# A change to a kernel

A Trainium2 kernel in Tile for eight cores. Each change is traced through the code before it is run; then its result is given, and at the end why.

## The inputs

From the reference program:

~~~python
kernel_name = 'mk_perceiver_d1_seqx_r2_eb7e4a'
~~~

The reference program's inputs, by name, type and shape, before any split over the cores:

~~~text
x: bfloat16 [8, 64, 512]
ctx_1024: bfloat16 [8, 1601, 512]
L0_xattn_Wq: bfloat16 [512, 512]
L0_xattn_bq: bfloat16 [512]
L0_xattn_Wkv: bfloat16 [512, 1024]
L0_xattn_bkv: bfloat16 [1024]
L0_xattn_Wproj: bfloat16 [512, 512]
L0_xattn_bproj: bfloat16 [512]
L0_attn_WQ: bfloat16 [16, 512, 64]
L0_attn_WK: bfloat16 [16, 512, 64]
L0_attn_WV_down: bfloat16 [16, 512, 64]
L0_attn_WV_up: bfloat16 [16, 64, 512]
L0_ffn_Wg: bfloat16 [512, 8]
L0_ffn_bg: bfloat16 [8]
L0_ffn_W1: bfloat16 [8, 512, 2048]
L0_ffn_b1: bfloat16 [8, 2048]
L0_ffn_W2: bfloat16 [8, 2048, 512]
L0_ffn_b2: bfloat16 [8, 512]
~~~

## The kernel

This version passes the check below.

~~~python
from concourse import mybir
import concourse.bass as bass
BF = mybir.dt.bfloat16
F32 = mybir.dt.float32
I32 = mybir.dt.int32
ALU = mybir.AluOpType
ACT = mybir.ActivationFunctionType
AX = mybir.AxisListType
GROUPS = [list(range(8))]
RANKS = ("core_a", "core_b", "hbm")
FMIN = -3.4028234663852886e38
LN_EXP_SET = 6
DEN_LO, DEN_HI = 1e-30, 1e35
def input_shard_spec():
    return {
        "x": (RANKS, None, None),
        "ctx_1024": (RANKS, None, None),
        "L0_ffn_W1": (RANKS, None, None),
        "L0_ffn_W2": (RANKS, None, None),
        "L0_ffn_b1": (RANKS, None),
        "L0_ffn_b2": (RANKS, None),
    }
def kernel(tc, ins, outs):
    nc = tc.nc
    V, S, G, T, SP = nc.vector, nc.scalar, nc.gpsimd, nc.tensor, nc.sync
    KG = [(1536, 1, 65), (0, 4, 128), (512, 4, 128), (1024, 4, 128)]
    with (
        tc.tile_pool(name="one", bufs=1) as one,
        tc.tile_pool(name="work", bufs=2) as work,
        tc.tile_pool(name="ps_a", bufs=2, space=bass.MemoryType.PSUM) as psa,
        tc.tile_pool(name="ps_b", bufs=2, space=bass.MemoryType.PSUM) as psb,
        tc.tile_pool(name="ps_c", bufs=2, space=bass.MemoryType.PSUM) as psc,
        tc.tile_pool(name="ps_d", bufs=1, space=bass.MemoryType.PSUM) as psd,
    ):
        def sb(name, shape, dt=BF):
            return one.tile(shape, dt, name=name)
        def wk_(name, shape, dt=BF):
            return work.tile(shape, dt, name=name, bufs=2 if name == "cT" else 1)
        def pa(shape, dt=F32):
            return psa.tile(shape, dt, name="pa")
        def pb(shape, dt=F32):
            return psb.tile(shape, dt, name="pb")
        def pc(shape, dt=F32):
            return psc.tile(shape, dt, name="pc")
        def row(ap):
            return ap.rearrange("(o c) -> o c", o=1)
        S.add_instruction(mybir.InstLoadActFuncSet(name=nc.get_next_instruction_name(), act_func_set_id=LN_EXP_SET, engine=mybir.EngineType.Activation, ins=[], outs=[]))
        ctx = ins["ctx_1024"][0]
        Wkv = ins["L0_xattn_Wkv"].rearrange("(k p) c -> p k c", p=128)
        ctx_sb = [sb(f"ctx{g}", [kw, nt, 512]) for g, (_, nt, kw) in enumerate(KG)]
        def load_ctx(g):
            r0, nt, kw = KG[g]
            SP.dma_start(out=ctx_sb[g][:], in_=ctx[r0:r0 + nt * kw, :].rearrange("(p t) d -> p t d", t=nt))
        wk = sb("wk", [128, 4, 512])
        wv = sb("wv", [128, 4, 512])
        wq = sb("wq", [128, 4, 512])
        bq = sb("bq", [1, 512])
        x_sb = sb("x_sb", [64, 512])
        bpj = sb("bpj", [64, 512])
        load_ctx(0)
        SP.dma_start(out=x_sb[:], in_=ins["x"][0])
        load_ctx(1)
        for h in range(2):
            SP.dma_start(out=wk[:, :, 256 * h:256 * h + 256], in_=Wkv[:, :, 256 * h:256 * h + 256])
        SP.dma_start(out=wq[:], in_=ins["L0_xattn_Wq"].rearrange("(k p) c -> p k c", p=128))
        SP.dma_start(out=bq[:], in_=row(ins["L0_xattn_bq"]))
        SP.dma_start(out=wv[:], in_=Wkv[:, :, 512:1024])
        load_ctx(2)
        load_ctx(3)
        wp = sb("wp", [128, 4, 512])
        SP.dma_start(out=wp[:], in_=ins["L0_xattn_Wproj"].rearrange("(k p) c -> p k c", p=128))
        SP.dma_start(out=bpj[:], in_=row(ins["L0_xattn_bproj"]).to_broadcast([64, 512]))
        bvT = sb("bvT", [128, 4])
        SP.dma_start(out=bvT[:], in_=ins["L0_xattn_bkv"][512:1024].rearrange("(k p) -> p k", p=128))
        def headw(name, key):
            t = one.tile([128, 4, 16, 64], BF, name=name, tag=name)
            for k in range(4):
                SP.dma_start(out=t[:, k], in_=ins[key].rearrange("n (k p) d -> k p n d", k=4)[k])
            return t
        wU = sb("wU", [128, 8, 512])
        SP.dma_start(out=wU[:], in_=ins["L0_attn_WV_up"].rearrange("(q h) d e -> (h d) q e", h=2))
        wK = headw("wK", "L0_attn_WK")
        wQ = headw("wQ", "L0_attn_WQ")
        wD = headw("wD", "L0_attn_WV_down")
        wg = sb("wg", [128, 4, 8])
        SP.dma_start(out=wg[:], in_=ins["L0_ffn_Wg"].rearrange("(k p) e -> p k e", k=4))
        bg = sb("bg", [64, 8])
        SP.dma_start(out=bg[:], in_=row(ins["L0_ffn_bg"]).to_broadcast([64, 8]))
        w1 = sb("w1", [128, 4, 2048])
        SP.dma_start(out=w1[:], in_=ins["L0_ffn_W1"][0].rearrange("(k p) h -> p k h", k=4))
        b1 = sb("b1", [128, 16])
        SP.dma_start(out=b1[:], in_=ins["L0_ffn_b1"][0].rearrange("(p k) -> p k", k=16))
        b2 = sb("b2", [1, 512])
        SP.dma_start(out=b2[:], in_=ins["L0_ffn_b2"][:, :])
        w2 = sb("w2", [128, 16, 512])
        SP.dma_start(out=w2[:], in_=ins["L0_ffn_W2"][0].rearrange("(p k) c -> p k c", k=16))
        ident = sb("ident", [128, 128])
        G.memset(ident[:], 0.0)
        G.affine_select(out=ident[:], in_=ident[:], compare_op=ALU.not_equal, fill=1.0, base=0, pattern=[[-1, 128]], channel_multiplier=1)
        qb = sb("qb", [128, 4, 256])
        V.memset(qb[:], 0.0)
        ones1 = sb("ones1", [1, 128])
        G.memset(ones1[:], 1.0)
        eps = sb("eps", [128, 1], F32)
        G.memset(eps[:], 1e-5)
        va = []
        for g, (_, nt, kw) in enumerate(KG):
            t = sb(f"va{g}", [kw, nt, 16, 33])
            G.memset(t[:, :, :, 32:33], 1.0)
            va.append(t)
        def ln_stats(src, n, tag):
            st = sb(tag + "_st", [n, 6], F32)
            V.bn_stats(out=st[:], in_=src)
            mv = sb(tag + "_mv", [n, 2], F32)
            V.bn_aggr(out=mv[:], in_=st[:])
            return mv
        def rsqrt(out, src, bias=0.0):
            n = src.shape[0]
            S.activation(out, src, ACT.Ln, bias=eps[0:n])
            S.activation(out, out, ACT.Exp, scale=-0.5, bias=bias)
        mv1 = ln_stats(x_sb[:], 64, "ln1")
        r1 = sb("r1", [64, 1], F32)
        rsqrt(r1[:], mv1[:, 1:2])
        xn1 = sb("xn1", [64, 512])
        V.tensor_scalar(out=xn1[:], in0=x_sb[:], scalar1=mv1[:, 0:1], scalar2=r1[:], op0=ALU.subtract, op1=ALU.mult)
        xn1T = sb("xn1T", [128, 4, 64])
        def q_proj():
            xps = pa([128, 4, 64], BF)
            for k in range(4):
                T.transpose(xps[:, k, :], xn1[:, k * 128:(k + 1) * 128], ident[0:64, 0:64])
            V.tensor_copy(xn1T[:], xps[:])
            qps = pb([128, 4, 64])
            for m in range(4):
                for k in range(4):
                    T.matmul(qps[:, m, :], wq[:, k, m * 128:(m + 1) * 128], xn1T[:, k, :], start=(m == 0 and k == 0), stop=False, skip_group_check=True)
                T.matmul(qps[:, m, :], bq[:, m * 128:(m + 1) * 128], ones1[:, 0:64], start=False, stop=True, skip_group_check=True)
            for j in range(4):
                V.tensor_copy(qb[32 * j:32 * j + 32, :, 64 * j:64 * j + 64], qps[32 * j:32 * j + 32])
        scale = 32 ** -0.5
        kT = [sb(f"kT{g}", [128, 4, nt * kw]) for g, (_, nt, kw) in enumerate(KG)]
        av = psd.tile([128, 2, 512], F32, name="av")
        def scores(g, t, negmax=None):
            _, nt, kw = KG[g]
            pt = work.tile([128, 8, 2, 64], BF, name="pt", bufs=3)
            for hf in range(2):
                ps = pc([128, 512])
                for i in range(2):
                    m = hf * 2 + i
                    T.matmul(ps[0:kw, i * 256:(i + 1) * 256], kT[g][:, m, t * kw:(t + 1) * kw], qb[:, m, :],
                             start=(i == 0), stop=True, skip_group_check=True)
                if negmax is not None:
                    sel, mT = negmax
                    for i in range(4):
                        T.matmul(ps[0:kw, i * 128:(i + 1) * 128], sel[:, hf * 4 + i, 0:kw], mT[:], start=False, stop=True, skip_group_check=True)
                S.activation(pt[0:kw, :, hf, :], ps[0:kw].rearrange("p (q n) -> p q n", n=64), ACT.Exp, scale=scale)
            return pt
        def attend(g, t, pt, first, last):
            kw = KG[g][2]
            for pr in range(8):
                b, q = pr // 4, pr % 4
                T.matmul(av[:, b, q * 66:q * 66 + 66], pt[0:kw, pr].rearrange("p h n -> p (h n)"), va[g][0:kw, t, pr::8, :],
                         start=(first and q == 0), stop=last, skip_group_check=True)
        pending = []
        for g, (_, nt, kw) in enumerate(KG):
            c = ctx_sb[g]
            cT = wk_("cT", [128, 4, 4, 128])
            for t in range(nt):
                ps = pa([128, 4, 128], BF)
                for k in range(4):
                    T.transpose(ps[:, k, 0:kw], c[:, t, k * 128:(k + 1) * 128], ident[0:kw, 0:kw])
                V.tensor_copy(cT[:, :, t, 0:kw], ps[:, :, 0:kw])
            n = nt * kw
            for m in range(4):
                ps = pb([128, 512])
                for k in range(4):
                    rhs = cT[:, k, :, :].rearrange("p t c -> p (t c)")[:, 0:n]
                    T.matmul(ps[:, 0:n], wk[:, k, m * 128:(m + 1) * 128], rhs, start=(k == 0), stop=(k == 3))
                (V.tensor_copy if m % 2 == 0 else S.copy)(kT[g][:, m, :], ps[:, 0:n])
            if g == 0:
                q_proj()
            for t in range(nt):
                ps = pb([128, 512])
                for k in range(4):
                    T.matmul(ps[0:kw, :], cT[:, k, t, 0:kw], wv[:, k, :], start=(k == 0), stop=(k == 3))
                V.tensor_copy(va[g][:, t, :, 0:32], ps[0:kw].rearrange("p (h d) -> p h d", d=32))
                pending.append((g, t, scores(g, t)))
                if len(pending) > 1:
                    pg, ptt, ppt = pending.pop(0)
                    attend(pg, ptt, ppt, pg == 0, False)
        pg, ptt, ppt = pending.pop(0)
        attend(pg, ptt, ppt, False, True)
        ln8 = sb("ln8", [128, 1], F32)
        G.memset(ln8[:], -2.0794415416798357)
        identf = sb("identf", [128, 128], F32)
        G.tensor_copy(identf[:], ident[:])
        mean1 = sb("mean1", [128, 128])
        G.memset(mean1[:], 1.0 / 512)
        blk = sb("blk", [128, 128])
        G.memset(blk[:], 0.0)
        G.memset(blk[0:64, 0:64], 1.0)
        G.memset(blk[64:128, 64:128], 1.0)
        blkf = sb("blkf", [128, 2], F32)
        G.tensor_copy(blkf[:], blk[:, 63:65])
        eye = sb("eye", [128, 64])
        maskT = sb("maskT", [128, 8, 64])
        G.memset(eye[:], 0.0)
        G.memset(maskT[:], 0.0)
        for h in range(2):
            hs = slice(64 * h, 64 * h + 64)
            G.affine_select(out=eye[hs], in_=eye[hs], compare_op=ALU.not_equal, fill=1.0, base=0, pattern=[[1, 64]], channel_multiplier=-1)
            G.affine_select(out=maskT[hs], in_=maskT[hs], compare_op=ALU.is_ge, fill=-1e30, base=0, pattern=[[0, 8], [-1, 64]], channel_multiplier=1)
        qk = sb("qk", [128, 8, 128])
        G.memset(qk[:], 0.0)
        iota8 = sb("iota8", [64, 8], F32)
        G.iota(iota8[:], pattern=[[1, 8]], base=0, channel_multiplier=0, allow_small_or_imprecise_dtypes=True)
        def centre(w, n, tag, by=1.0):
            rm = sb(tag + "_rm", [128, n], F32)
            rmb = sb(tag + "_rmb", [128, n])
            for k in range(n):
                jk = wk_("cjunk", [128, 512])
                S.activation(jk[:], w[:, k, :], ACT.Identity, accum_out=rm[:, k:k + 1])
            V.tensor_scalar(out=rm[:], in0=rm[:], scalar1=1.0 / 512, scalar2=None, op0=ALU.mult)
            V.tensor_scalar(out=rmb[:], in0=rm[:], scalar1=by, scalar2=None, op0=ALU.mult)
            for k in range(n):
                if by == 1.0:
                    G.tensor_scalar(out=w[:, k, :], in0=w[:, k, :], scalar1=rm[:, k:k + 1], scalar2=None, op0=ALU.subtract)
                else:
                    G.tensor_scalar(out=w[:, k, :], in0=w[:, k, :], scalar1=rm[:, k:k + 1], scalar2=by, op0=ALU.subtract, op1=ALU.mult)
            return w, rmb
        wpc, wpm = centre(wp, 4, "wp")
        wUc, wUm = centre(wU, 8, "wU", 1.0 / 16)
        xb = sb("xb", [64, 512], F32)
        G.tensor_tensor(out=xb[:], in0=x_sb[:], in1=bpj[:], op=ALU.add)
        mvb = ln_stats(xb[:], 64, "xb")
        V.tensor_scalar(out=xb[:], in0=xb[:], scalar1=mvb[:, 0:1], scalar2=None, op0=ALU.subtract)
        bw = pa([128, 8])
        for m in range(4):
            for k in range(4):
                T.matmul(bw[:, m:m + 1], wpc[:, k, m * 128:(m + 1) * 128], bvT[:, k:k + 1], start=(m == 0 and k == 0), stop=True, skip_group_check=True)
        bws = sb("bws", [128, 4], F32)
        V.tensor_copy(bws[:], bw[:, 0:4])
        xrp = pa([128, 4, 64])
        for m in range(4):
            T.transpose(xrp[:, m, :], xb[:, m * 128:(m + 1) * 128], identf[0:64, 0:64])
        xrT = sb("xrT", [128, 4, 64], F32)
        V.tensor_tensor(out=xrT[:], in0=xrp[:], in1=bws[:].unsqueeze(2).to_broadcast([128, 4, 64]), op=ALU.add)
        B4 = [128, 4, 64]
        B8 = [128, 8, 64]
        rec = sb("rec", [128, 8], F32)
        aoT = sb("aoT", [128, 2, 128])
        x1T = sb("x1T", B4, F32)
        x2T = sb("x2T", B4, F32)
        xn3T = sb("xn3T", B4)
        vd = sb("vd", B8)
        def bc(ap, n):
            return ap.unsqueeze(1).to_broadcast([ap.shape[0], n, ap.shape[1]])
        def cross_out():
            ao = wk_("ao", [128, 8, 32])
            avv = av[:, :, 0:264].rearrange("p b (q c) -> p b q c", q=4)
            for h in range(2):
                hs = slice(64 * h, 64 * h + 64)
                V.reciprocal(rec[hs].rearrange("p (b q) -> p b q", b=2), avv[hs, :, :, 33 * h + 32])
                V.tensor_tensor(out=ao[hs].rearrange("p (b q) d -> p b q d", b=2), in0=avv[hs, :, :, 33 * h:33 * h + 32],
                                in1=rec[hs].rearrange("p (b q) -> p b q", b=2).unsqueeze(3).to_broadcast([64, 2, 4, 32]), op=ALU.mult)
            aops = pa([128, 2, 128], BF)
            for b in range(2):
                T.transpose(aops[:, b, :], ao[:, 4 * b:4 * b + 4, :].rearrange("p q d -> p (q d)"), ident[:])
            V.tensor_copy(aoT[:, 0], aops[:, 0])
            S.copy(aoT[:, 1], aops[:, 1])
            prj = pb(B4)
            for i, (b, h) in enumerate([(0, 0), (0, 1), (1, 0), (1, 1)]):
                for m in range(4):
                    T.matmul(prj[:, m, :], wpc[:, 2 * h + b, m * 128:(m + 1) * 128], aoT[:, b, 64 * h:64 * h + 64],
                             start=(i == 0 and m == 0), stop=(i == 3), skip_group_check=True)
            x1b = wk_("x1b", B4)
            V.tensor_tensor(out=x1b[:], in0=prj[:], in1=xrT[:], op=ALU.add)
            V.tensor_tensor(out=x1T[:], in0=prj[:], in1=xrT[:], op=ALU.add)
            return x1b
        def rstd_cols(xbf, tag):
            sq = wk_(tag + "sq", B4)
            S.activation(sq[:], xbf, ACT.Square)
            vps = pa([128, 64])
            for k in range(4):
                T.matmul(vps[:], mean1[:], sq[:, k, :], start=(k == 0), stop=(k == 3))
            r = wk_(tag + "r", [128, 64], F32)
            rsqrt(r[:], vps[:])
            return r, sq
        def headproj(w, x1b, pool):
            ps = pool(B8)
            for pr in range(8):
                for k in range(4):
                    T.matmul(ps[:, pr, :], w[:, k, 2 * pr:2 * pr + 2, :].rearrange("p n d -> p (n d)"), x1b[:, k, :],
                             start=(pr == 0 and k == 0), stop=(k == 3), skip_group_check=True)
            return ps
        def finish(x1b, r2, dn):
            dl = pb(B4)
            for pr in range(8):
                for m in range(4):
                    T.matmul(dl[:, m, :], wUc[:, pr, m * 128:(m + 1) * 128], vd[:, pr, :], start=(pr == 0 and m == 0), stop=(pr == 7), skip_group_check=True)
            x2b = wk_("x2b", B4)
            V.tensor_tensor(out=x2b[:], in0=dl[:], in1=dn[:], op=ALU.add)
            V.tensor_tensor(out=x2T[:], in0=dl[:], in1=dn[:], op=ALU.add)
            r3, _ = rstd_cols(x2b[:], "c")
            V.tensor_tensor(out=xn3T[:], in0=x2T[:], in1=bc(r3[:], 4), op=ALU.mult)
        def resid(r2):
            rp = wk_("rp", [128, 64], F32)
            G.tensor_scalar(out=rp[:], in0=r2[:], scalar1=1.0, scalar2=None, op0=ALU.add)
            dn = wk_("dn", B4, F32)
            G.tensor_tensor(out=dn[:], in0=x1T[:], in1=bc(rp[:], 4), op=ALU.mult)
            return dn
        x1b = cross_out()
        sT = pc(B8)
        T.matmul(sT[:].rearrange("p a b -> p (a b)"), ident[:], maskT[:].rearrange("p a b -> p (a b)"), start=True, stop=True, skip_group_check=True)
        kps = headproj(wK, x1b, pb)
        r2, sq2 = rstd_cols(x1b[:], "b")
        vr = pa([128, 4])
        for h in range(2):
            for k in range(4):
                T.matmul(vr[64 * h:64 * h + 64, 0:1], sq2[:, k, :], mean1[:, 0:1], start=(k == 0), stop=(k == 3))
        rq = sb("rq", [128, 1], F32)
        rsqrt(rq[:], vr[:, 0:1], ln8[:])
        kS = sb("kS", B8)
        V.tensor_tensor(out=kS[:], in0=kps[:], in1=bc(r2[:], 8), op=ALU.mult)
        qps = headproj(wQ, x1b, pb)
        V.tensor_copy(qk[0:64, :, 0:64], qps[0:64])
        S.copy(qk[64:128, :, 64:128], qps[64:128])
        kq = sb("kq", B8, F32)
        V.tensor_tensor(out=kq[:], in0=qps[:], in1=kS[:], op=ALU.mult)
        dps = headproj(wD, x1b, pb)
        dT = sb("dT", B8)
        V.tensor_tensor(out=dT[:], in0=dps[:], in1=bc(r2[:], 8), op=ALU.mult)
        for pr in range(8):
            T.matmul(sT[:, pr, :], qk[:, pr, :], kS[:, pr, :], start=False, stop=True, skip_group_check=True)
        dg = pa([128, 4, 2])
        for i in range(4):
            T.matmul(dg[:, i, :], kq[:, 2 * i:2 * i + 2, :].rearrange("p a b -> p (a b)"), blkf[:], start=(i == 0), stop=True, skip_group_check=True)
        dge = sb("dge", [128, 8], F32)
        S.activation(dge[:], dg[:].rearrange("p a b -> p (a b)"), ACT.Exp, scale=rq[:])
        dn = resid(r2)
        ex = sb("ex", B8)
        S.activation(ex[:], sT[:], ACT.Exp, scale=rq[:])
        exf = ex[:].rearrange("p a b -> p (a b)")
        d2 = pa([128, 4, 2])
        for i in range(4):
            T.matmul(d2[:, i, :], exf[:, i * 128:(i + 1) * 128], blk[:, 63:65], start=(i == 0), stop=True, skip_group_check=True)
        rr = sb("rr", [128, 8], F32)
        V.reciprocal(rr[:], d2[:].rearrange("p a b -> p (a b)"))
        rrb = sb("rrb", [128, 8])
        V.tensor_tensor(out=rrb[:], in0=rr[:], in1=dge[:], op=ALU.mult)
        nps = pc(B8)
        for i in range(4):
            for h in range(2):
                T.matmul(nps[64 * h:64 * h + 64].rearrange("p a b -> p (a b)")[:, i * 128:(i + 1) * 128], rrb[:, 2 * i + h:2 * i + h + 1].to_broadcast([128, 64]), ident[:],
                         start=(i == 0), stop=True, skip_group_check=True)
        V.tensor_tensor(out=vd[:], in0=nps[:], in1=dT[:], op=ALU.mult)
        junk = sb("junk", B8)
        zc = sb("zc", [128, 1], F32)
        V.tensor_scalar(out=junk[:], in0=sT[:], scalar1=0.0, scalar2=0.0, op0=ALU.is_equal, op1=ALU.add, accum_out=zc[:])
        bad = sb("bad", [128, 3, 8], F32)
        V.tensor_scalar(out=bad[:, 0], in0=d2[:].rearrange("p a b -> p (a b)"), scalar1=DEN_LO, scalar2=None, op0=ALU.is_ge)
        V.scalar_tensor_tensor(out=bad[:, 0], in0=d2[:].rearrange("p a b -> p (a b)"), scalar=DEN_HI, in1=bad[:, 0], op0=ALU.is_le, op1=ALU.mult)
        V.tensor_scalar(out=bad[:, 1], in0=rec[:], scalar1=1.0 / DEN_HI, scalar2=None, op0=ALU.is_ge)
        V.scalar_tensor_tensor(out=bad[:, 1], in0=rec[:], scalar=1.0 / DEN_LO, in1=bad[:, 1], op0=ALU.is_le, op1=ALU.mult)
        V.tensor_scalar(out=bad[:, 2], in0=bad[:, 0], scalar1=zc[:], scalar2=None, op0=ALU.is_gt)
        V.tensor_tensor(out=bad[:, 1], in0=bad[:, 1], in1=bad[:, 2], op=ALU.min)
        okm = sb("okm", [128, 1], F32)
        V.tensor_reduce(out=okm[:], in_=bad[:, 1], axis=AX.X, op=ALU.min)
        okb = sb("okb", [128, 1])
        V.tensor_copy(okb[:], okm[:])
        fps = pa([1, 1])
        T.matmul(fps[:], okb[:], blk[:, 0:1], start=True, stop=False)
        T.matmul(fps[:], okb[:], blk[:, 64:65], start=False, stop=True)
        flag = sb("flag", [1, 1], I32)
        V.tensor_scalar(out=flag[:], in0=fps[:], scalar1=127.5, scalar2=None, op0=ALU.is_lt)
        finish(x1b, r2, dn)
        fv = nc.values_load(flag[0:1, 0:1], min_val=0, max_val=1)
        with tc.If(fv != 0):
            mx = wk_("mx", [128, 8], F32)
            mg = wk_("mg", [128, 8, 4], F32)
            for g, (_, nt, kw) in enumerate(KG):
                for p in range(8):
                    ps = pb([128, 512])
                    m, i = p // 2, p % 2
                    T.matmul(ps[:, 0:nt * kw], qb[:, m, i * 128:(i + 1) * 128], kT[g][:, m, :], start=True, stop=True)
                    V.tensor_reduce(out=mg[:, p, g:g + 1], in_=ps[:, 0:nt * kw], axis=AX.X, op=ALU.max)
            V.tensor_reduce(out=mx[:], in_=mg[:], axis=AX.X, op=ALU.max)
            mps = pa([8, 128])
            T.transpose(mps[:], mx[:], identf[:])
            mT = wk_("mT", [8, 128])
            V.tensor_scalar(out=mT[:], in0=mps[:], scalar1=-1.0, scalar2=None, op0=ALU.mult)
            sel = wk_("sel", [8, 8, 128])
            V.tensor_copy(sel[:], ident[0:8, 0:8].unsqueeze(2).to_broadcast([8, 8, 128]))
            tiles = [(g, t) for g, (_, nt, _) in enumerate(KG) for t in range(nt)]
            for i, (g, t) in enumerate(tiles):
                attend(g, t, scores(g, t, (sel, mT)), i == 0, i == len(tiles) - 1)
            x1c = cross_out()
            s2, _ = rstd_cols(x1c[:], "e")
            G.memset(qk[:], 0.0)
            kps = headproj(wK, x1c, pb)
            for h in range(2):
                hs = slice(64 * h, 64 * h + 64)
                V.tensor_tensor(out=qk[hs, :, 64 * h:64 * h + 64], in0=kps[hs], in1=bc(s2[hs], 8), op=ALU.mult)
            qps = headproj(wQ, x1c, pb)
            qT = wk_("qT", B8)
            V.tensor_tensor(out=qT[:], in0=qps[:], in1=bc(s2[:], 8), op=ALU.mult)
            sc = pc(B8)
            for pr in range(8):
                T.matmul(sc[:, pr, :], qk[:, pr, :], qT[:, pr, :], start=(pr == 0), stop=True, skip_group_check=True)
            dps = headproj(wD, x1c, pb)
            dTe = wk_("dTe", B8)
            V.tensor_tensor(out=dTe[:], in0=dps[:], in1=bc(s2[:], 8), op=ALU.mult)
            tri = wk_("tri", B8, F32)
            V.tensor_copy(tri[:], sc[:])
            for h in range(2):
                hs = slice(64 * h, 64 * h + 64)
                G.affine_select(out=tri[hs], in_=tri[hs], compare_op=ALU.is_ge, fill=0.0, base=0, pattern=[[0, 8], [1, 64]], channel_multiplier=-1)
            zz = wk_("zz", B8, F32)
            V.tensor_scalar(out=zz[:], in0=tri[:], scalar1=0.0, scalar2=FMIN, op0=ALU.is_equal, op1=ALU.mult)
            V.tensor_tensor(out=tri[:], in0=tri[:], in1=zz[:], op=ALU.add)
            mz = wk_("mz", [128, 8], F32)
            V.tensor_reduce(out=mz[:], in_=tri[:], axis=AX.X, op=ALU.max)
            V.tensor_tensor(out=tri[:], in0=tri[:], in1=mz[:].unsqueeze(2).to_broadcast(B8), op=ALU.subtract)
            S.activation(tri[:], tri[:], ACT.Exp, scale=0.125)
            V.tensor_reduce(out=mz[:], in_=tri[:], axis=AX.X, op=ALU.add)
            V.reciprocal(mz[:], mz[:])
            V.tensor_tensor(out=tri[:], in0=tri[:], in1=bc(eye[:], 8), op=ALU.mult)
            rr = wk_("rr", B8)
            V.tensor_tensor(out=rr[:], in0=tri[:], in1=mz[:].unsqueeze(2).to_broadcast(B8), op=ALU.mult)
            aps = pc(B8)
            T.matmul(aps[:].rearrange("p a b -> p (a b)"), blk[:], rr[:].rearrange("p a b -> p (a b)"), start=True, stop=True)
            V.tensor_tensor(out=vd[:], in0=aps[:], in1=dTe[:], op=ALU.mult)
            finish(x1c, s2, resid(s2))
        every = sb("every", [128, 8, 4, 64])
        with tc.collective(replica_groups=GROUPS, shared_outs=[every[:]], sems=1) as cc:
            inc = cc.remote_dma_broadcast_einops(every[:], xn3T[:], remote_sem=cc.sems[0], repeat="R p k t -> S p R k t")
            cc.wait_inc(cc.sems[0], inc, acquire=[every[:]])
        lps = pa([64, 8])
        for k in range(4):
            T.matmul(lps[:], xn3T[:, k, :], wg[:, k, :], start=(k == 0), stop=(k == 3))
        lg = sb("lg", [64, 8], F32)
        V.tensor_tensor(out=lg[:], in0=lps[:], in1=bg[:], op=ALU.add)
        m8 = sb("m8", [64, 8], F32)
        V.max(out=m8[:], in_=lg[:])
        i8 = sb("i8", [64, 8], mybir.dt.uint32)
        V.max_index(out=i8[:], in_max=m8[:], in_values=lg[:])
        if8 = sb("if8", [64, 8], F32)
        V.tensor_copy(if8[:], i8[:])
        V.tensor_scalar(out=lg[:], in0=lg[:], scalar1=m8[:, 0:1], scalar2=None, op0=ALU.subtract)
        ge = sb("ge", [64, 8], F32)
        zs = sb("zs", [64, 1], F32)
        S.activation(ge[:], lg[:], ACT.Exp, accum_out=zs[:])
        V.reciprocal(zs[:], zs[:])
        mk = sb("mk", [64, 8], F32)
        V.tensor_scalar(out=mk[:], in0=iota8[:], scalar1=if8[:, 0:1], scalar2=None, op0=ALU.is_equal)
        V.scalar_tensor_tensor(out=mk[:], in0=iota8[:], scalar=if8[:, 1:2], in1=mk[:], op0=ALU.is_equal, op1=ALU.add)
        gs = sb("gs", [64, 1], F32)
        V.tensor_scalar(out=ge[:], in0=ge[:], scalar1=zs[:], scalar2=None, op0=ALU.mult)
        V.tensor_tensor(out=ge[:], in0=ge[:], in1=mk[:], op=ALU.mult)
        V.tensor_reduce(out=gs[:], in_=ge[:], axis=AX.X, op=ALU.add)
        V.tensor_scalar(out=gs[:], in0=gs[:], scalar1=1e-12, scalar2=None, op0=ALU.max)
        V.reciprocal(gs[:], gs[:])
        gate = sb("gate", [64, 8, 1], F32)
        V.tensor_scalar(out=gate[:, :, 0], in0=ge[:], scalar1=gs[:], scalar2=None, op0=ALU.mult)
        gcol = sb("gcol", [128, 4, 1], F32)
        with tc.collective(replica_groups=GROUPS, shared_outs=[gcol[:]], sems=1) as cc:
            inc = cc.remote_dma_broadcast_einops(gcol[:], gate[:], remote_sem=cc.sems[0], rearrange="R (t p) S c -> S (R p) t c", sizes={"t": 4, "p": 16})
            cc.wait_inc(cc.sems[0], inc, acquire=[gcol[:]])
        mups = pa([64, 4])
        i = 0
        for b in range(2):
            for h in range(2):
                T.matmul(mups[:, 0:1], aoT[:, b, 64 * h:64 * h + 64], wpm[:, 2 * h + b:2 * h + b + 1], start=(i == 0), stop=False)
                i += 1
        for pr in range(8):
            T.matmul(mups[:, 0:1], vd[:, pr, :], wUm[:, pr:pr + 1], start=False, stop=(pr == 7))
        bvm = pa([64, 4])
        for k in range(4):
            T.matmul(bvm[:, 0:1], bvT[:, k:k + 1].to_broadcast([128, 64]), wpm[:, k:k + 1], start=(k == 0), stop=(k == 3))
        mu = sb("mu", [64, 1], F32)
        V.tensor_tensor(out=mu[:], in0=mups[:, 0:1], in1=mvb[:, 0:1], op=ALU.add)
        V.tensor_tensor(out=mu[:], in0=bvm[:, 0:1], in1=mu[:], op=ALU.add)
        xp = pa([64, 4, 128])
        for m in range(4):
            T.transpose(xp[:, m, :], x2T[:, m, :], identf[:])
        x2n = sb("x2n", [64, 512], F32)
        V.tensor_scalar(out=x2n[:], in0=xp[:].rearrange("p a b -> p (a b)"), scalar1=mu[:], scalar2=None, op0=ALU.add)
        hT = sb("hT", [128, 16, 4, 8, 16])
        for m in range(16):
            ps = pb([128, 512])
            for k in range(4):
                T.matmul(ps[:], w1[:, k, m::16], every[:, :, k, :], start=(k == 0), stop=(k == 3))
            S.activation(hT[:, m].rearrange("p t s q -> p s t q"), ps[:].rearrange("p (s t q) -> p s t q", s=8, t=4), ACT.Gelu, bias=b1[:, m:m + 1])
        yy = sb("yy", [128, 4, 512])
        z = sb("z", [64, 512])
        fo = sb("fo", [64, 512])
        fin = [one.tile([32, 8, 512], BF, name=f"fin{i}", tag=("wK", "wQ")[i]) for i in range(2)]
        for half in range(2):
            zs_ = slice(32 * half, 32 * half + 32)
            for t in (2 * half, 2 * half + 1):
                ps = pc([128, 512])
                for m in range(16):
                    T.matmul(ps[:], hT[:, m, t].rearrange("p s q -> p (s q)"), w2[:, m, :], start=(m == 0), stop=False)
                T.matmul(ps[:], ones1[:], b2[:], start=False, stop=True)
                V.tensor_scalar(out=yy[:, t, :], in0=ps[:], scalar1=gcol[:, t, :], scalar2=None, op0=ALU.mult)
            with tc.collective(replica_groups=GROUPS, shared_outs=[z[zs_]], shared_ins=[yy[:, 2 * half:2 * half + 2]], sems=1) as cc:
                src = yy[:, 2 * half:2 * half + 2]
                inc = cc.remote_dma_broadcast_einops(z[zs_], src, remote_sem=cc.sems[0], reduce="R (S p) t n -> S (t p) n", op=ALU.add)
                cc.wait_inc(cc.sems[0], inc, acquire=[z[zs_]], acquire_for_writing=[src])
            V.tensor_tensor(out=fo[zs_], in0=z[zs_], in1=x2n[zs_], op=ALU.add)
            with tc.collective(replica_groups=GROUPS, shared_outs=[fin[half][:]], sems=1) as cc:
                inc = cc.remote_dma_broadcast_einops(fin[half][:], fo[zs_], remote_sem=cc.sems[0], repeat="R p f -> S p R f")
                cc.wait_inc(cc.sems[0], inc, acquire=[fin[half][:]])
            SP.dma_start(out=outs[0][:, zs_, :].rearrange("b p f -> p b f"), in_=fin[half][:])
~~~

## The check

Each version is built for the chip and then run in the instruction-level simulator with its race detector on. The run must end, and the outputs must be finite and agree with the reference within bounds. A version can fail by a data race, a semaphore race, a deadlock, NaN or inf, wrong values, a read of memory that it has not written, or a refusal by the build. The simulator fills memory that was never written with NaN and refuses most reads of bytes that still belong to an earlier tile. Tile gives a tile its slot at its first write; tiles of one tag take their slots in the order in which the code first writes them, while other ready work may be reordered; a deadlock over slots is found when the kernel is built.

## Change 1, to the kernel above

~~~diff
--- before.py
+++ after.py
@@ -10,6 +10,7 @@
 RANKS = ("core_a", "core_b", "hbm")
 FMIN = -3.4028234663852886e38
 LN_EXP_SET = 6
+CAP = 256
 DEN_LO, DEN_HI = 1e-30, 1e35
 def input_shard_spec():
     return {
@@ -32,8 +33,8 @@
         tc.tile_pool(name="ps_c", bufs=2, space=bass.MemoryType.PSUM) as psc,
         tc.tile_pool(name="ps_d", bufs=1, space=bass.MemoryType.PSUM) as psd,
     ):
-        def sb(name, shape, dt=BF):
-            return one.tile(shape, dt, name=name)
+        def sb(name, shape, dt=BF, tag=None):
+            return one.tile(shape, dt, name=name, tag=tag or name)
         def wk_(name, shape, dt=BF):
             return work.tile(shape, dt, name=name, bufs=2 if name == "cT" else 1)
         def pa(shape, dt=F32):
@@ -211,8 +212,20 @@
             G.affine_select(out=maskT[hs], in_=maskT[hs], compare_op=ALU.is_ge, fill=-1e30, base=0, pattern=[[0, 8], [-1, 64]], channel_multiplier=1)
         qk = sb("qk", [128, 8, 128])
         G.memset(qk[:], 0.0)
-        iota8 = sb("iota8", [64, 8], F32)
+        iota8 = sb("iota8", [128, 8], F32)
         G.iota(iota8[:], pattern=[[1, 8]], base=0, channel_multiplier=0, allow_small_or_imprecise_dtypes=True)
+        iotaC = sb("iotaC", [128, CAP])
+        G.iota(iotaC[:], pattern=[[1, CAP]], base=1, channel_multiplier=0, allow_small_or_imprecise_dtypes=True)
+        upto = sb("upto", [128, 128])
+        G.memset(upto[:], 1.0)
+        G.affine_select(out=upto[:], in_=upto[:], compare_op=ALU.is_ge, fill=0.0, base=0, pattern=[[1, 128]], channel_multiplier=-1)
+        onesb = sb("onesb", [128, 128])
+        G.memset(onesb[:], 1.0)
+        yov = sb("yov", [128, 2, 4, 256])
+        G.memset(yov[:], 0.0)
+        pidf = sb("pidf", [128, 1], F32)
+        pid = nc.gpsimd.partition_id()
+        G.tensor_copy(pidf[:], iota8[:, bass.ds(pid, 1)])
         def centre(w, n, tag, by=1.0):
             rm = sb(tag + "_rm", [128, n], F32)
             rmb = sb(tag + "_rmb", [128, n])
@@ -250,7 +263,8 @@
         aoT = sb("aoT", [128, 2, 128])
         x1T = sb("x1T", B4, F32)
         x2T = sb("x2T", B4, F32)
-        xn3T = sb("xn3T", B4)
+        pay = sb("pay", [64, 528])
+        x2c = sb("x2c", [64, 512], F32)
         vd = sb("vd", B8)
         def bc(ap, n):
             return ap.unsqueeze(1).to_broadcast([ap.shape[0], n, ap.shape[1]])
@@ -300,8 +314,22 @@
             x2b = wk_("x2b", B4)
             V.tensor_tensor(out=x2b[:], in0=dl[:], in1=dn[:], op=ALU.add)
             V.tensor_tensor(out=x2T[:], in0=dl[:], in1=dn[:], op=ALU.add)
-            r3, _ = rstd_cols(x2b[:], "c")
-            V.tensor_tensor(out=xn3T[:], in0=x2T[:], in1=bc(r3[:], 4), op=ALU.mult)
+            sq = wk_("csq", B4)
+            S.activation(sq[:], x2b[:], ACT.Square)
+            vr = pa([64, 4])
+            for k in range(4):
+                T.matmul(vr[:, 0:1], sq[:, k, :], mean1[:, 0:1], start=(k == 0), stop=(k == 3))
+            r3 = wk_("r3", [64, 1], F32)
+            rsqrt(r3[:], vr[:, 0:1])
+            xp = pb([64, 4, 128])
+            for m in range(4):
+                T.transpose(xp[:, m, :], x2T[:, m, :], identf[:])
+            V.tensor_scalar(out=pay[:, 0:512], in0=xp[:].rearrange("p a b -> p (a b)"), scalar1=r3[:], scalar2=None, op0=ALU.mult)
+            lps = pa([64, 8])
+            for k in range(4):
+                T.matmul(lps[:], x2b[:, k, :], wg[:, k, :], start=(k == 0), stop=(k == 3))
+            V.scalar_tensor_tensor(out=pay[:, 512:528].bitcast(F32), in0=lps[:], scalar=r3[:], in1=bg[:], op0=ALU.mult, op1=ALU.add)
+            S.copy(x2c[:], xp[:].rearrange("p a b -> p (a b)"))
         def resid(r2):
             rp = wk_("rp", [128, 64], F32)
             G.tensor_scalar(out=rp[:], in0=r2[:], scalar1=1.0, scalar2=None, op0=ALU.add)
@@ -430,41 +458,89 @@
             T.matmul(aps[:].rearrange("p a b -> p (a b)"), blk[:], rr[:].rearrange("p a b -> p (a b)"), start=True, stop=True)
             V.tensor_tensor(out=vd[:], in0=aps[:], in1=dTe[:], op=ALU.mult)
             finish(x1c, s2, resid(s2))
-        every = sb("every", [128, 8, 4, 64])
-        with tc.collective(replica_groups=GROUPS, shared_outs=[every[:]], sems=1) as cc:
-            inc = cc.remote_dma_broadcast_einops(every[:], xn3T[:], remote_sem=cc.sems[0], repeat="R p k t -> S p R k t")
-            cc.wait_inc(cc.sems[0], inc, acquire=[every[:]])
-        lps = pa([64, 8])
-        for k in range(4):
-            T.matmul(lps[:], xn3T[:, k, :], wg[:, k, :], start=(k == 0), stop=(k == 3))
-        lg = sb("lg", [64, 8], F32)
-        V.tensor_tensor(out=lg[:], in0=lps[:], in1=bg[:], op=ALU.add)
-        m8 = sb("m8", [64, 8], F32)
-        V.max(out=m8[:], in_=lg[:])
-        i8 = sb("i8", [64, 8], mybir.dt.uint32)
-        V.max_index(out=i8[:], in_max=m8[:], in_values=lg[:])
-        if8 = sb("if8", [64, 8], F32)
-        V.tensor_copy(if8[:], i8[:])
-        V.tensor_scalar(out=lg[:], in0=lg[:], scalar1=m8[:, 0:1], scalar2=None, op0=ALU.subtract)
-        ge = sb("ge", [64, 8], F32)
-        zs = sb("zs", [64, 1], F32)
-        S.activation(ge[:], lg[:], ACT.Exp, accum_out=zs[:])
-        V.reciprocal(zs[:], zs[:])
-        mk = sb("mk", [64, 8], F32)
-        V.tensor_scalar(out=mk[:], in0=iota8[:], scalar1=if8[:, 0:1], scalar2=None, op0=ALU.is_equal)
-        V.scalar_tensor_tensor(out=mk[:], in0=iota8[:], scalar=if8[:, 1:2], in1=mk[:], op0=ALU.is_equal, op1=ALU.add)
-        gs = sb("gs", [64, 1], F32)
-        V.tensor_scalar(out=ge[:], in0=ge[:], scalar1=zs[:], scalar2=None, op0=ALU.mult)
-        V.tensor_tensor(out=ge[:], in0=ge[:], in1=mk[:], op=ALU.mult)
-        V.tensor_reduce(out=gs[:], in_=ge[:], axis=AX.X, op=ALU.add)
-        V.tensor_scalar(out=gs[:], in0=gs[:], scalar1=1e-12, scalar2=None, op0=ALU.max)
-        V.reciprocal(gs[:], gs[:])
-        gate = sb("gate", [64, 8, 1], F32)
-        V.tensor_scalar(out=gate[:, :, 0], in0=ge[:], scalar1=gs[:], scalar2=None, op0=ALU.mult)
-        gcol = sb("gcol", [128, 4, 1], F32)
-        with tc.collective(replica_groups=GROUPS, shared_outs=[gcol[:]], sems=1) as cc:
-            inc = cc.remote_dma_broadcast_einops(gcol[:], gate[:], remote_sem=cc.sems[0], rearrange="R (t p) S c -> S (R p) t c", sizes={"t": 4, "p": 16})
-            cc.wait_inc(cc.sems[0], inc, acquire=[gcol[:]])
+        ev = sb("ev", [128, 4, 528])
+        with tc.collective(replica_groups=GROUPS, shared_outs=[ev[:]], sems=1) as cc:
+            inc = cc.remote_dma_broadcast_einops(ev[:], pay[:], remote_sem=cc.sems[0], repeat="R (t p) f -> S (R p) t f", sizes={"t": 4, "p": 16})
+            cc.wait_inc(cc.sems[0], inc, acquire=[ev[:]])
+        lgv = ev[:, :, 512:528].bitcast(F32)
+        m8 = sb("m8", [128, 4, 8], F32)
+        i8 = sb("i8", [128, 4, 8], mybir.dt.uint32)
+        for t in range(4):
+            V.max(out=m8[:, t, :], in_=lgv[:, t, :])
+        for t in range(4):
+            V.max_index(out=i8[:, t, :], in_max=m8[:, t, :], in_values=lgv[:, t, :])
+        s1 = sb("s1", [128, 4], F32)
+        sel = sb("sel", [128, 4])
+        V.tensor_scalar(out=s1[:], in0=i8[:, :, 0], scalar1=pidf[:], scalar2=None, op0=ALU.is_equal)
+        V.scalar_tensor_tensor(out=sel[:], in0=i8[:, :, 1], scalar=pidf[:], in1=s1[:], op0=ALU.is_equal, op1=ALU.add)
+        pos = pa([128, 8])
+        T.matmul(pos[:, 0:4], upto[:], sel[:], start=True, stop=False, skip_group_check=True)
+        for t in range(1, 4):
+            T.matmul(pos[:, t:4], onesb[:], sel[:, 0:4 - t], start=False, stop=(t == 3), skip_group_check=True)
+        for t in range(4):
+            T.matmul(pos[:, 4:5], onesb[:], sel[:, t:t + 1], start=False, stop=(t == 3), skip_group_check=True)
+        p1 = sb("p1", [128, 4], F32)
+        V.tensor_tensor(out=p1[:], in0=pos[:, 0:4], in1=sel[:], op=ALU.mult)
+        def gather(P, p, xg):
+            xps = [pb([128, 2, CAP]) for _ in range(2)]
+            for t in range(4):
+                V.tensor_scalar(out=P[:, t, :], in0=iotaC[:], scalar1=p[:, t:t + 1], scalar2=None, op0=ALU.is_equal)
+                for k in range(4):
+                    T.matmul(xps[k // 2][:, k % 2, :], ev[:, t, k * 128:(k + 1) * 128], P[:, t, :],
+                             start=(t == 0 and k % 2 == 0), stop=(t == 3), skip_group_check=True)
+            V.tensor_copy(xg[:, 0:2, :], xps[0][:])
+            S.copy(xg[:, 2:4, :], xps[1][:])
+        def transposed(P, PT):
+            for c in range(2):
+                ps = pa([128, 4, 128], BF)
+                for t in range(4):
+                    T.transpose(ps[:, t, :], P[:, t, c * 128:(c + 1) * 128], ident[:])
+                (V.tensor_copy if c else S.copy)(PT[:, c, :, :], ps[:])
+        def ffn1(xg, h):
+            for m in range(16):
+                ps = pb([128, CAP])
+                for k in range(4):
+                    T.matmul(ps[:], w1[:, k, m::16], xg[:, k, :], start=(k == 0), stop=(k == 3))
+                S.activation(h[:, m, :], ps[:], ACT.Gelu, bias=b1[:, m:m + 1])
+        def ffn2(h, y, dh):
+            cols = slice(256 * dh, 256 * dh + 256)
+            for c in range(2):
+                ps = pc([128, 256])
+                for m in range(16):
+                    T.matmul(ps[:], h[:, m, c * 128:(c + 1) * 128], w2[:, m, cols], start=(m == 0), stop=False)
+                T.matmul(ps[:], ones1[:], b2[:, cols], start=False, stop=True)
+                V.tensor_copy(y[:, c, :], ps[:])
+        def scatter(PT, y, dh, add, out):
+            for t in range(4):
+                ps = pb([128, 256])
+                for c in range(2):
+                    T.matmul(ps[:], PT[:, c, t, :], y[:, c, :], start=(c == 0), stop=(c == 1))
+                V.scalar_tensor_tensor(out=out[:, dh, t, :], in0=ps[:], scalar=gate[:, t:t + 1], in1=add[:, dh, t, :], op0=ALU.mult, op1=ALU.add)
+        P = sb("P", [128, 4, CAP])
+        PT = sb("PT", [128, 2, 4, 128])
+        xg = sb("xg", [128, 4, CAP])
+        hT = sb("hT", [128, 16, CAP], tag="wU")
+        gather(P, p1, xg)
+        cnt = sb("cnt", [1, 1], I32)
+        V.tensor_copy(cnt[:], pos[0:1, 4:5])
+        dl9 = sb("dl9", [128, 4, 9], F32)
+        V.tensor_tensor(out=dl9[:, :, 0:8], in0=lgv, in1=m8[:, :, 0:1].to_broadcast([128, 4, 8]), op=ALU.subtract)
+        V.tensor_tensor(out=dl9[:, :, 8:9], in0=m8[:, :, 1:2], in1=m8[:, :, 0:1], op=ALU.subtract)
+        S.activation(dl9[:], dl9[:], ACT.Exp)
+        zz4 = sb("zz4", [128, 4], F32)
+        V.tensor_reduce(out=zz4[:], in_=dl9[:, :, 0:8], axis=AX.X, op=ALU.add)
+        e2 = dl9[:, :, 8]
+        gd = sb("gd", [128, 4], F32)
+        V.tensor_scalar(out=gd[:], in0=e2, scalar1=1.0, scalar2=None, op0=ALU.add)
+        V.scalar_tensor_tensor(out=gd[:], in0=zz4[:], scalar=1e-12, in1=gd[:], op0=ALU.mult, op1=ALU.max)
+        V.reciprocal(gd[:], gd[:])
+        gate = sb("gate", [128, 4], F32)
+        V.tensor_tensor(out=gate[:], in0=sel[:], in1=s1[:], op=ALU.subtract)
+        V.tensor_tensor(out=gate[:], in0=gate[:], in1=e2, op=ALU.mult)
+        V.tensor_tensor(out=gate[:], in0=gate[:], in1=s1[:], op=ALU.add)
+        V.tensor_tensor(out=gate[:], in0=gate[:], in1=gd[:], op=ALU.mult)
+        ffn1(xg, hT)
+        transposed(P, PT)
         mups = pa([64, 4])
         i = 0
         for b in range(2):
@@ -479,35 +555,36 @@
         mu = sb("mu", [64, 1], F32)
         V.tensor_tensor(out=mu[:], in0=mups[:, 0:1], in1=mvb[:, 0:1], op=ALU.add)
         V.tensor_tensor(out=mu[:], in0=bvm[:, 0:1], in1=mu[:], op=ALU.add)
-        xp = pa([64, 4, 128])
-        for m in range(4):
-            T.transpose(xp[:, m, :], x2T[:, m, :], identf[:])
         x2n = sb("x2n", [64, 512], F32)
-        V.tensor_scalar(out=x2n[:], in0=xp[:].rearrange("p a b -> p (a b)"), scalar1=mu[:], scalar2=None, op0=ALU.add)
-        hT = sb("hT", [128, 16, 4, 8, 16])
-        for m in range(16):
-            ps = pb([128, 512])
-            for k in range(4):
-                T.matmul(ps[:], w1[:, k, m::16], every[:, :, k, :], start=(k == 0), stop=(k == 3))
-            S.activation(hT[:, m].rearrange("p t s q -> p s t q"), ps[:].rearrange("p (s t q) -> p s t q", s=8, t=4), ACT.Gelu, bias=b1[:, m:m + 1])
-        yy = sb("yy", [128, 4, 512])
-        z = sb("z", [64, 512])
-        fo = sb("fo", [64, 512])
-        fin = [one.tile([32, 8, 512], BF, name=f"fin{i}", tag=("wK", "wQ")[i]) for i in range(2)]
-        for half in range(2):
-            zs_ = slice(32 * half, 32 * half + 32)
-            for t in (2 * half, 2 * half + 1):
-                ps = pc([128, 512])
-                for m in range(16):
-                    T.matmul(ps[:], hT[:, m, t].rearrange("p s q -> p (s q)"), w2[:, m, :], start=(m == 0), stop=False)
-                T.matmul(ps[:], ones1[:], b2[:], start=False, stop=True)
-                V.tensor_scalar(out=yy[:, t, :], in0=ps[:], scalar1=gcol[:, t, :], scalar2=None, op0=ALU.mult)
-            with tc.collective(replica_groups=GROUPS, shared_outs=[z[zs_]], shared_ins=[yy[:, 2 * half:2 * half + 2]], sems=1) as cc:
-                src = yy[:, 2 * half:2 * half + 2]
-                inc = cc.remote_dma_broadcast_einops(z[zs_], src, remote_sem=cc.sems[0], reduce="R (S p) t n -> S (t p) n", op=ALU.add)
-                cc.wait_inc(cc.sems[0], inc, acquire=[z[zs_]], acquire_for_writing=[src])
-            V.tensor_tensor(out=fo[zs_], in0=z[zs_], in1=x2n[zs_], op=ALU.add)
-            with tc.collective(replica_groups=GROUPS, shared_outs=[fin[half][:]], sems=1) as cc:
-                inc = cc.remote_dma_broadcast_einops(fin[half][:], fo[zs_], remote_sem=cc.sems[0], repeat="R p f -> S p R f")
-                cc.wait_inc(cc.sems[0], inc, acquire=[fin[half][:]])
-            SP.dma_start(out=outs[0][:, zs_, :].rearrange("b p f -> p b f"), in_=fin[half][:])
+        V.tensor_scalar(out=x2n[:], in0=x2c[:], scalar1=mu[:], scalar2=None, op0=ALU.add)
+        y = sb("y", [128, 2, 2, 256])
+        ncnt = nc.values_load(cnt[0:1, 0:1], min_val=0, max_val=512)
+        with tc.If(ncnt > CAP):
+            p2 = wk_("p2", [128, 4], F32)
+            V.tensor_scalar(out=p2[:], in0=p1[:], scalar1=float(-CAP), scalar2=None, op0=ALU.add)
+            P2 = sb("P2", [128, 4, CAP], tag="wq")
+            PT2 = sb("PT2", [128, 2, 4, 128], tag="wk")
+            xg2 = sb("xg2", [128, 4, CAP], tag="wv")
+            h2 = sb("h2", [128, 16, CAP], tag="wD")
+            y2 = wk_("y2", [128, 2, 256])
+            gather(P2, p2, xg2)
+            transposed(P2, PT2)
+            ffn1(xg2, h2)
+            for dh in range(2):
+                ffn2(h2, y2, dh)
+                scatter(PT2, y2, dh, yov, yov)
+        yy = sb("yy", [128, 2, 4, 256])
+        z = sb("z", [64, 2, 256])
+        fo = sb("fo", [64, 2, 256])
+        fin = [one.tile([64, 8, 256], BF, name=f"fin{i}", tag=("wK", "wQ")[i]) for i in range(2)]
+        for dh in range(2):
+            ffn2(hT, y[:, dh], dh)
+            scatter(PT, y[:, dh], dh, yov, yy)
+            with tc.collective(replica_groups=GROUPS, shared_outs=[z[:, dh]], shared_ins=[yy[:, dh]], sems=1) as cc:
+                inc = cc.remote_dma_broadcast_einops(z[:, dh], yy[:, dh], remote_sem=cc.sems[0], reduce="R (S p) t n -> S (t p) n", op=ALU.add)
+                cc.wait_inc(cc.sems[0], inc, acquire=[z[:, dh]], acquire_for_writing=[yy[:, dh]])
+            V.tensor_tensor(out=fo[:, dh], in0=z[:, dh], in1=x2n[:, 256 * dh:256 * dh + 256], op=ALU.add)
+            with tc.collective(replica_groups=GROUPS, shared_outs=[fin[dh][:]], sems=1) as cc:
+                inc = cc.remote_dma_broadcast_einops(fin[dh][:], fo[:, dh], remote_sem=cc.sems[0], repeat="R p f -> S p R f")
+                cc.wait_inc(cc.sems[0], inc, acquire=[fin[dh][:]])
+            SP.dma_start(out=outs[0][:, :, 256 * dh:256 * dh + 256].rearrange("b p f -> p b f"), in_=fin[dh][:])
~~~

### Trace

1. The hunks, in order.
 - `CAP = 256`; `sb` gains `tag`.
 - Constants: `iota8` grows to 128 partitions; `iotaC`, `upto`, `onesb`, `yov`, `pidf` are new; `partition_id` is read on GpSimd.
 - `xn3T` goes; `pay` [64,528] and `x2c` come.
 - `finish` normalises in token rows: tags `csq`, `r3`; PSUM `pa` (vr, lps) and `pb` (xp).
 - The two broadcasts (`every`, `gcol`) become one into `ev` [128,4,528]; routing is computed on all 512 tokens; `gather`, `transposed`, `ffn1`, `ffn2`, `scatter` are new; `hT` shares tag `wU`.
 - The tail adds `tc.If(ncnt > CAP)` with tags wq, wk, wv, wD; output is split by column halves; `fin` keeps tags wK, wQ.

2. `sb`: `tag=tag or name`. Previously distinct names with `bufs=1` stayed live together, so the tag already followed the name. Nothing changes for old tiles.

3. Constants. `iotaC` is bf16, values 1..256; integers to 256 are exact in bf16. `upto` keeps 1 where column − partition >= 0, so upto[k,m]=1 for k<=m, an inclusive prefix when used as lhsT. `yov` is zeroed over its whole shape before any read. `pidf` copies `iota8[:, bass.ds(pid, 1)]`, eight columns, id 0..7. That the id equals the R/S rank is not visible in the printed lines.

4. `finish`. `vr[:, 0:1]` = sum over d of sq/512 per token, [64,1]. `rsqrt` uses `eps[0:64]`. `xp` is 4·128 fp32 = 2048 bytes, one bank; column m·128+p is feature m·128+p. Does one transpose destroy another in that bank? Clearing bits leaves data alone, and nothing accumulates there. `pay[:, 512:528].bitcast(F32)` starts at byte 1024 and holds 8 floats. `in0=lps` is the only PSUM tensor input; `r3` and `bg` are in SBUF with 64 rows. All 528 columns are written. Logits become r3·(x2b·wg)+bg, algebraically the old ones. The VectorE and ScalarE reads of `xp` share a bank, and Tile serialises a same-bank pair. Closed.

5. Slots in `finish`: `pb` holds dl then xp, and dl's readers need only dn and their outputs x2b/x2T. `pa` holds vr then lps; the reader of lps needs r3, which comes from vr. No cycle. The second call inside the first `If` rewrites pay and x2c after the first call.

6. Broadcast: "R (t p) f -> S (R p) t f", t=4, p=16. Core R token 16t+p lands at partition 16R+p, slot t. R=0 gives partitions 0..15, R=7 gives 112..127; all 128×4×528 elements arrive. The wait names `ev`. `lgv` has t stride 264 floats, and 1056 bytes divides by 4.

7. Routing. For t=0..3 `V.max` and `V.max_index` fill m8 and i8 entirely. `s1` compares uint32 `i8[:, :, 0]` with fp32 `pidf`; small indices convert exactly, as VectorE converts integer inputs to fp32. `sel` is 0 or 1 in bf16.

8. `pos`, one bank. `upto` with start=True clears the bank and writes columns 0:4. t=1 adds sel[:,0:3] to 1:4; t=2 adds sel[:,0:2] to 2:4; t=3 adds sel[:,0:1] to 3:4. Column 3 thus has prior totals of columns 2, 1, 0. Column 4 starts with start=False: does it pick up stale data? Its bit is clear after the bank clear, so the first write overwrites; the Trainium skill's PSUM page states this, and the next three add. Column 0 never receives stop=True. That page says `last_mm` has no observable effect, and `skip_group_check=True` is given, so the values are unaffected; whether a builder check minds is unseen.

9. `p1` is 0 for unselected tokens and 1..count otherwise. P matches 1..256; 0 matches none. In overflow p2 = p1−256: unselected −256, first batch −255..0, second 1..256. At most 512 tokens select an expert, so two batches cover all.

10. `gather`: two `pb` tiles of 2048 bytes are both slots. t=0: k=0 starts bank 0, k=1 overwrites its other half with bits clear; k=2 and k=3 do the same for bank 1. t=1, 2 add; t=3 stops. Could the two-slot claim deadlock? Earlier pb tiles are released by ops independent of gather, and the copies need only gather's matmuls. xg[p,k,c] is feature k·128+p, matching w1's "(k p)".

11. Gates: dl9 column 8 becomes e2; gd = max(1e-12·zz4, 1+e2); gate = (s1 + (sel−s1)·e2)/gd. The old form p/max(p1+p2,1e-12), scaled by the sum, is the same. Every column of dl9 is written before Exp.

12. FFN: hidden = 16p+m for `m::16`, `b1` and w2's "(p k)". hT[:, m, 128 slots] as lhsT and w2[:, m, 256 columns] give [128,256]. Empty slots hold gelu(b1), finite, and have zero rows in PT. `transposed`: PT[slot, c, t, token]; contraction over slots restores tokens. `scatter` has one PSUM input and an SBUF `add`; unselected rows get gate 0 times 0.

13. Shared tags. hT 16·256·2 = 8192 bytes equals wU's 8·512·2; wU's last readers are both `finish` calls, while mups uses wUm. P2 2048 in wq, PT2 2048 in wk, xg2 2048 in wv, each 4096 and last read in the attention projections. h2 8192 fits wD, last read by dps in the first `If`. fin 8·256·2 = 4096 fits wK and wQ. Is any later tile waiting on an older one still needed? No later line reads those weights.

14. `pa` slots after routing: pos is freed by p1 and the cnt copy, both written before `transposed`; the two transposes are freed by copies; then mups and bvm coexist in two slots. `pc` has one tile per ffn2 trip. Banks 2+2+2+2 = 8. No cycle.

15. Second `If`: ncnt differs by core. It holds the p2 computation, gather, transposed, ffn1, ffn2 and scatter, no collective, so peers never wait inside a branch skipped elsewhere. `gate` is written before it. y2 is reused in order for dh=0, 1; `yov` as in1 and out is the same pattern elementwise.

16. Output: dh=0 and 1 use disjoint columns of y, yy, z and fo. The reduce maps (S p), t to token t·16+p, inverse to step 6. The first waits acquire z[:, dh]; fin's wait acquires fin[dh] before the store. x2n = x2c+mu, and mu is [64,1]. Increments are removed together with their waits, each inside its own collective.

17. Space, rounded to 32 bytes. Through w2: 99488. Through kT: 130272. Through the new constants: 139744. Through x2T: 145632; vd and pay/x2c: 149760; through flag: 156256; ev and routing: 160832; through y: 171392; yy, z, fo: 177536. Work: cT 8192, pt 6144, the others 16640, total 30976. Sum 208512 against about 208 KiB: about 4,300 bytes spare. Net growth is about 0.8 KiB because hT moved into wU.

18. Weighing. No trace step reaches a race, cycle, stale read or wrong value. Riskiest new access: the unstarted column `pos[:, 4:5]` feeding the branch, closed by the bank clear in `T.matmul(pos[:, 0:4], upto[:], sel[:], start=True, ...)`. Remaining doubt lies in builder acceptance of the uint32 comparison, the dynamic `bass.ds(pid, 1)` and the einops form, and in the tight space. The forecast is a pass.

Verdict before the run: it passes the check (chance of passing: 72 in 100).

### Result

The version produced NaN or inf.

~~~text
concourse.bass_interp.WorkerFailure: Worker process crashed during simulation: 4 (exit code 1), 8 (exit code 1)
Worker 4 raised bass_rust.NonfiniteError: pay_835 has 2 nan elements, 0.005918560606060606%
(The other workers' errors are in this exception's `raised`, and on stderr.)
~~~

## Trying a fix

Worker 4's line names two NaN elements in pay_835; 2 of 64·528 = 33792 is the printed 0.0059 percent, so the tile was counted as bf16. The change made `pay` a bf16 tile but writes eight fp32 logits per row through `pay[:, 512:528].bitcast(F32)`. The low half of each logit holds mantissa bits; read as bf16 they form a NaN in nearly 1 case of 256, about two among 64·8. The likely reader is the broadcast, which takes `pay[:]` as bf16 after both writes. The logits themselves need not be NaN. The repair needs a carrier whose every element is finite. An fp32 tile serves: a pair of finite bf16 values has a finite exponent in its high half. `ev` carries the same bits and changes too.

~~~diff
--- before.py
+++ after.py
@@ -264,5 +264,5 @@
         x1T = sb("x1T", B4, F32)
         x2T = sb("x2T", B4, F32)
-        pay = sb("pay", [64, 528])
+        pay = sb("pay", [64, 264], F32)
         x2c = sb("x2c", [64, 512], F32)
         vd = sb("vd", B8)
@@ -325,9 +325,9 @@
             for m in range(4):
                 T.transpose(xp[:, m, :], x2T[:, m, :], identf[:])
-            V.tensor_scalar(out=pay[:, 0:512], in0=xp[:].rearrange("p a b -> p (a b)"), scalar1=r3[:], scalar2=None, op0=ALU.mult)
+            V.tensor_scalar(out=pay[:, 0:256].bitcast(BF), in0=xp[:].rearrange("p a b -> p (a b)"), scalar1=r3[:], scalar2=None, op0=ALU.mult)
             lps = pa([64, 8])
             for k in range(4):
                 T.matmul(lps[:], x2b[:, k, :], wg[:, k, :], start=(k == 0), stop=(k == 3))
-            V.scalar_tensor_tensor(out=pay[:, 512:528].bitcast(F32), in0=lps[:], scalar=r3[:], in1=bg[:], op0=ALU.mult, op1=ALU.add)
+            V.scalar_tensor_tensor(out=pay[:, 256:264], in0=lps[:], scalar=r3[:], in1=bg[:], op0=ALU.mult, op1=ALU.add)
             S.copy(x2c[:], xp[:].rearrange("p a b -> p (a b)"))
         def resid(r2):
@@ -459,9 +459,10 @@
             V.tensor_tensor(out=vd[:], in0=aps[:], in1=dTe[:], op=ALU.mult)
             finish(x1c, s2, resid(s2))
-        ev = sb("ev", [128, 4, 528])
+        ev = sb("ev", [128, 4, 264], F32)
         with tc.collective(replica_groups=GROUPS, shared_outs=[ev[:]], sems=1) as cc:
             inc = cc.remote_dma_broadcast_einops(ev[:], pay[:], remote_sem=cc.sems[0], repeat="R (t p) f -> S (R p) t f", sizes={"t": 4, "p": 16})
             cc.wait_inc(cc.sems[0], inc, acquire=[ev[:]])
-        lgv = ev[:, :, 512:528].bitcast(F32)
+        lgv = ev[:, :, 256:264]
+        evb = ev[:, :, 0:256].bitcast(BF)
         m8 = sb("m8", [128, 4, 8], F32)
         i8 = sb("i8", [128, 4, 8], mybir.dt.uint32)
@@ -487,5 +488,5 @@
                 V.tensor_scalar(out=P[:, t, :], in0=iotaC[:], scalar1=p[:, t:t + 1], scalar2=None, op0=ALU.is_equal)
                 for k in range(4):
-                    T.matmul(xps[k // 2][:, k % 2, :], ev[:, t, k * 128:(k + 1) * 128], P[:, t, :],
+                    T.matmul(xps[k // 2][:, k % 2, :], evb[:, t, k * 128:(k + 1) * 128], P[:, t, :],
                              start=(t == 0 and k % 2 == 0), stop=(t == 3), skip_group_check=True)
             V.tensor_copy(xg[:, 0:2, :], xps[0][:])
~~~

The broadcast now reads fp32 elements: 256 pairs of finite bf16 values and eight finite logits per row. Sizes stay 1056 bytes for `pay` and 4224 for `ev`, so space and increments do not move. New risks are the bitcast from a wide to a narrow dtype on a slice, and later code the first failure hid, such as routing near ties and the overflow branch. A pass is likelier than not. Chance of passing: 80 in 100.

The patched version passed the check.

The run confirms that with `pay` and `ev` both declared fp32 the check passes; it was not run on a chip. The patch only quiets the check: the same values are packed into the same 1056 bytes per row and read back through views of their own dtypes. It gives up no part of the change. No run tested the `ev` hunk alone, and the code shows no further place to mend.

## Why change 1 failed

The message's percentage shows that the non-finite check counted all of `pay` as bf16, its declared dtype, although an fp32 view wrote part of it; the passing run bears this out. Which access raised the error is not named. The broadcast's `pay[:]` has the declared dtype too, so the runs do not separate a check by the tile's dtype from one by the access's dtype. Before the change nothing mixed the two: `xn3T` was broadcast as bf16 values and `gate` as fp32 values, each from a tile of its own dtype. No computed value was wrong.

On a chip the same bytes would be copied without a cast and read through the fp32 view `lgv`, so only the checker objects.

The trace in hindsight. Step 4 met the line and passed it. It quoted "`pay[:, 512:528].bitcast(F32)` starts at byte 1024 and holds 8 floats", tested alignment, operands and coverage, and closed. It never read the sixteen columns under the tile's own dtype, bf16. Step 6 did the same for the broadcast's read of `pay[:]`, a bf16 view of those columns; `ev` carries the same bits, but the code reads them there only through the fp32 view `lgv`.

`def sb(name, shape, dt=BF, tag=None)` together with `sb("pay", [64, 528])` shows the dtype. With the lower halves taken as uniform bits, a clean run over eight cores was very unlikely.

Step 18 placed the doubt in builder acceptance and space instead of the mixed-dtype payload.

To carry over. When a change packs fp32 values into a bf16 tile through `bitcast`, read the stored halves under the dtype of each view that reads them, which is the tile's declared dtype where the read takes no bitcast: this simulator's non-finite check can count fp32 mantissa bits as bf16 NaN.
